# A change to a kernel

A Trainium2 kernel in Tile for eight cores. Each change is traced through the code before it is run; then its result is given, and at the end why.

## The inputs

From the reference program:

~~~python
kernel_name = 'mk_seq_postln_d1_jaxref_r8_99d7b2'
~~~

The reference program's inputs, by name, type and shape, before any split over the cores:

~~~text
L0_attn_x: bfloat16 [32, 256, 128]
L0_attn_qkv_w: bfloat16 [384, 128]
L0_attn_qkv_b: bfloat16 [384]
L0_attn_proj_w: bfloat16 [128, 128]
L0_attn_proj_b: bfloat16 [128]
L0_ffn_ln1_w: bfloat16 [128]
L0_ffn_c_attn_w: bfloat16 [128, 384]
L0_ffn_c_proj_w: bfloat16 [128, 128]
L0_ffn_ln2_w: bfloat16 [128]
L0_ffn_router_w: bfloat16 [128, 8]
L0_ffn_w1: bfloat16 [128, 2048]
L0_ffn_w2: bfloat16 [2048, 128]
~~~

## The kernel

This version passes the check below.

~~~python
import math
import numpy as np
import ml_dtypes
from concourse import mybir
import concourse.bass as bass
BF = mybir.dt.bfloat16
F16 = mybir.dt.float16
F32 = mybir.dt.float32
U32 = mybir.dt.uint32
ALU = mybir.AluOpType
ACTF = mybir.ActivationFunctionType
AX = mybir.AxisListType
NB = 4
SC = 1.0 / math.sqrt(8.0)
EPS = 1e-5
def input_shard_spec():
    return {"L0_attn_x": (("core_a", "core_b", "hbm"), None, None)}
def _consts():
    bf = ml_dtypes.bfloat16
    c = {}
    perm = np.zeros((128, 256), np.float32)
    perm[:, :128] = np.eye(128)
    for i in range(64):
        perm[2 * i + 1, 128 + 2 * i] = -1.0
        perm[2 * i, 128 + 2 * i + 1] = 1.0
    pos = np.arange(256, dtype=np.float64)
    inv = 1.0 / 10000.0 ** (np.arange(0, 8, 2) / 8.0)
    ang = pos[:, None] * inv[None, :]
    cos = np.repeat(np.cos(ang), 2, axis=1)
    sin = np.repeat(np.sin(ang), 2, axis=1)
    cs = np.stack([cos[:, ::1], sin[:, ::1]], 1).reshape(2, 128, 16).transpose(1, 0, 2).reshape(128, 32)
    r = np.arange(128)
    mk = np.zeros((128, 6), np.float32)
    for j in range(2):
        mk[:, j] = (r // 16) % 2 == j
    for j in range(4):
        mk[:, 2 + j] = (r // 8) % 4 == j
    hm = np.zeros((128, 8, 8), np.float32)
    for h in range(8):
        hm[h * 16 : h * 16 + 8, h, :] = 1.0
    iota = np.tile(np.arange(8, dtype=np.float32), (128, 1))
    c["cf"] = np.concatenate([cs, mk, hm.reshape(128, 64), iota], 1).astype(np.float32)
    tri = (r[None, :] >= r[:, None]).astype(np.float32)
    pool = np.zeros((128, 8), np.float32)
    pool[r, r % 8] = 1.0
    ones0 = np.zeros((128, 128), np.float32)
    ones0[0] = 1.0
    c["cb"] = np.concatenate([np.eye(128, dtype=np.float32), perm, ones0], 1).astype(bf)
    c["cb2"] = np.concatenate([np.tile(tri, (1, 4)), pool], 1).astype(bf)
    il = np.zeros((128, 2, 2, 128), np.float16)
    for t in range(2):
        for s in range(2):
            for p in range(128):
                q = 2 * p + s - 128 * t
                if 0 <= q < 128:
                    il[q, t, s, p] = 1.0
    c["ch"] = np.concatenate([np.eye(128, dtype=np.float16), il.reshape(128, 512)], 1)
    return c
def kernel(tc, ins, outs):
    nc = tc.nc
    out = outs[0]
    ins = {k: v[tuple(slice(None) for _ in v.shape)] for k, v in ins.items()}
    x = ins["L0_attn_x"]
    cst = {k: nc.inline_tensor(v, name="c_" + k) for k, v in _consts().items()}
    V, S, G, T, SY = nc.vector, nc.scalar, nc.gpsimd, nc.tensor, nc.sync
    with (
        tc.sbuf_pool(name="const", bufs=1) as cp,
        tc.sbuf_pool(name="pers", bufs=1) as pp,
        tc.sbuf_pool(name="work", bufs=3) as wp,
        tc.sbuf_pool(name="ptile", bufs=6) as ptp,
        tc.sbuf_pool(name="hpool", bufs=6) as hp,
        tc.psum_pool(name="psS", bufs=2) as psS,
        tc.psum_pool(name="psA", bufs=1) as psA,
        tc.psum_pool(name="psM", bufs=2) as psM,
        tc.psum_pool(name="psZ", bufs=1) as psZ,
    ):
        def load(name, ap, shape, dt, eng=SY):
            t = cp.tile(shape, dt, name=name)
            eng.dma_start(out=t[:], in_=ap)
            return t
        xs = pp.tile([128, 8, 128], BF, name="xs")
        xr = x.rearrange("b (t p) c -> p b t c", p=128)
        xsv = xs[:].rearrange("p (b t) c -> p b t c", t=2)
        SY.dma_start(out=xsv[:, 0], in_=xr[:, 0])
        cb = load("cb", cst["cb"][:, :], [128, 512], BF, S)
        qkvw = cp.tile([128, 3, 128], BF, name="qkvw")
        SY.dma_start(out=qkvw[:], in_=ins["L0_attn_qkv_w"].rearrange("(k p) c -> p k c", p=128))
        braw = cp.tile([1, 512], BF, name="braw")
        qkvb = ins["L0_attn_qkv_b"]
        S.dma_start(out=braw[:, 0:384], in_=qkvb.unsqueeze(0))
        cf = load("cf", cst["cf"][:, :], [128, 110], F32, S)
        ch = load("ch", cst["ch"][:, :], [128, 640], F16)
        cb2 = load("cb2", cst["cb2"][:, :], [128, 520], BF)
        SY.dma_start(out=xsv[:, 1:4], in_=xr[:, 1:4])
        ident, perm, ones0 = cb[:, 0:128], cb[:, 128:384], cb[:, 384:512]
        ident16, ilv = ch[:, 0:128], ch[:, 128:640].rearrange("p (t s q) -> p t s q", t=2, s=2)
        csv, mk, hm, iota8 = cf[:, 0:32].rearrange("p (t k d) -> p t k d", t=2, k=2), cf[:, 32:38], cf[:, 38:102], cf[:, 102:110]
        tri, pool8 = cb2[:, 0:512], cb2[:, 512:520]
        bvcol = cp.tile([128, 1], BF, name="bvcol")
        SY.dma_start(out=bvcol[:], in_=qkvb[256:384].unsqueeze(1))
        pw = cp.tile([128, 128], BF, name="pw")
        SY.dma_start(out=pw[:], in_=ins["L0_attn_proj_w"][:, :])
        pbraw = cp.tile([1, 128], BF, name="pbraw")
        SY.dma_start(out=pbraw[:], in_=ins["L0_attn_proj_b"].unsqueeze(0))
        lnw = cp.tile([128, 2], BF, name="lnw")
        SY.dma_start(out=lnw[:, 0:1], in_=ins["L0_ffn_ln1_w"].unsqueeze(1))
        SY.dma_start(out=lnw[:, 1:2], in_=ins["L0_ffn_ln2_w"].unsqueeze(1))
        caw = cp.tile([128, 384], BF, name="caw")
        SY.dma_start(out=caw[:], in_=ins["L0_ffn_c_attn_w"][:, :])
        cpw = cp.tile([128, 128], BF, name="cpw")
        SY.dma_start(out=cpw[:], in_=ins["L0_ffn_c_proj_w"][:, :])
        rtw = cp.tile([128, 8], BF, name="rtw")
        SY.dma_start(out=rtw[:], in_=ins["L0_ffn_router_w"][:, :])
        w1 = cp.tile([128, 2048], BF, name="w1")
        SY.dma_start(out=w1[:], in_=ins["L0_ffn_w1"][:, :])
        w2 = cp.tile([128, 16, 128], BF, name="w2")
        SY.dma_start(out=w2[:], in_=ins["L0_ffn_w2"].rearrange("(k p) c -> p k c", p=128))
        lnwf = cp.tile([128, 2], F32, name="lnwf")
        mhalf = cp.tile([128, 2], F32, name="mhalf")
        econ = cp.tile([128, 2], F32, name="econ")
        caws = cp.tile([128, 384], F16, name="caws")
        w1s = cp.tile([128, 2048], F16, name="w1s")
        rtws = cp.tile([128, 8], F16, name="rtws")
        sh1 = cp.tile([128, 1], F32, name="sh1")
        sh2 = cp.tile([128, 1], F32, name="sh2")
        brow = cp.tile([128, 512], BF, name="brow")
        va = []
        for i in range(8):
            t = pp.tile([128, 2, 16, 9], F16, name=f"va{i}")
            va.append(t)
        rl_all = pp.tile([128, 8, 32], F32, name="rl_all")
        xT = pp.tile([128, 8, 128], BF, name="xT")
        wcat = cp.tile([128, 512], BF, name="wcat")
        wv = cp.tile([128, 128], BF, name="wv")
        pwT = cp.tile([128, 128], F16, name="pwT")
        prow = cp.tile([128, 128], F16, name="prow")
        qka = [pp.tile([128, 2, 32, 16], F16, name=f"qka{i}") for i in range(2)]
        kwa = [pp.tile([128, 2, 16, 16], F16, name=f"kwa{i}") for i in range(2)]
        cna = [pp.tile([128, 2, 16, 16], F16, name=f"cna{i}") for i in range(2)]
        kq1 = [pp.tile([128, 2, 4, 256], F16, name=f"kq1{i}") for i in range(3)]
        kq2 = [pp.tile([128, 4, 256], F16, name=f"kq2{i}") for i in range(4)]
        qms = [pp.tile([128, 2, 2, 256], F16, name=f"qm{i}") for i in range(3)]
        qm2s = [pp.tile([128, 4, 256], F16, name=f"qm2{i}") for i in range(3)]
        x1s = [pp.tile([128, 2, 128], F16, name=f"x1{i}") for i in range(4)]
        xn1T = [pp.tile([128, 2, 128], F16, name=f"xn1T{i}") for i in range(4)]
        xn2T = [pp.tile([128, 2, 128], F16, name=f"xn2T{i}") for i in range(4)]
        z2s = [pp.tile([128, 2, 128], F16, name=f"z2{i}") for i in range(4)]
        gates = [pp.tile([128, 8, 2], F32, name=f"gt{i}") for i in range(4)]
        fins = [pp.tile([128, 2, 128], BF, name=f"fin{i}") for i in range(4)]
        everys = [pp.tile([128, 8, 256], BF, name=f"every{i}") for i in range(4)]
        avs, zps = {}, {}
        def qka_init(i, eng):
            eng.memset(qka[i][:], 0.0)
            eng.memset(qka[i][:, :, 16:32, 8:9], 1.0)
        def rstd(dst, var, n):
            e = wp.tile([128, n], F32, name="rse")
            G.tensor_scalar(out=e[:], in0=var, scalar1=EPS, scalar2=1.0, op0=ALU.add, op1=ALU.mult)
            G.tensor_tensor(out=dst, in0=e[:], in1=mhalf[:, 0:n], op=ALU.pow)
        def prep_late():
            G.memset(prow[:], 0.0)
            G.tensor_copy(out=lnwf[:], in_=lnw[:])
            pt = psM.tile([128, 128], BF, name="m")
            T.transpose(pt[:], pw[:], ident)
            V.tensor_copy(out=pwT[:], in_=pt[:])
            yield
            pt = psM.tile([1, 128], F32, name="m")
            T.matmul(pt[:], lhsT=bvcol[:], rhs=pwT[:], start=True, stop=True)
            V.tensor_tensor(out=prow[0:1, :], in0=pt[:], in1=pbraw[:], op=ALU.add)
            G.tensor_scalar(out=caws[:], in0=caw[:], scalar1=lnwf[:, 0:1], scalar2=1.0, op0=ALU.mult, op1=ALU.mult)
            yield
        def prep_moe():
            G.tensor_scalar(out=rtws[:], in0=rtw[:], scalar1=lnwf[:, 1:2], scalar2=1.0, op0=ALU.mult, op1=ALU.mult)
            for k in range(8):
                G.tensor_scalar(out=w1s[:, 256 * k : 256 * k + 256], in0=w1[:, 256 * k : 256 * k + 256],
                                scalar1=lnwf[:, 1:2], scalar2=1.0, op0=ALU.mult, op1=ALU.mult)
                yield
        def zero(eng, *aps):
            for ap in aps:
                eng.memset(ap, 0.0)
                yield
        def stageA1(b):
            qk, kw, cn, kq, vb = qka[b % 2], kwa[b % 2], cna[b % 2], kq1[b % 3], va[b]
            E = V if b == 0 else G
            copy = S.copy if b < 2 else V.tensor_copy
            pt = psM.tile([128, 2, 128], BF, name="m")
            for t in range(2):
                T.transpose(pt[:, t, :], xs[:, 2 * b + t, :], ident)
            V.tensor_copy(out=xT[:, 2 * b : 2 * b + 2, :], in_=pt[:])
            if b == 0:
                pt = psM.tile([128, 512], F32, name="m")
                for k in range(2):
                    T.matmul(pt[:, 256 * k : 256 * k + 256], lhsT=qkvw[:, k, :], rhs=perm, start=True, stop=True)
                for k in range(2):
                    (V.tensor_copy if k == 0 else S.copy)(
                        out=wcat[:].rearrange("p (s k c) -> p k s c", s=2, k=2)[:, k],
                        in_=pt[:].rearrange("p (k s c) -> p k s c", s=2, k=2)[:, k],
                    )
            yield
            for t in range(2):
                ps = psM.tile([128, 512], F32, name="m")
                T.matmul(ps[:], lhsT=xT[:, 2 * b + t, :], rhs=wcat[:], start=True, stop=False)
                T.matmul(ps[:], lhsT=ones0, rhs=brow[:], start=False, stop=True)
                t1 = wp.tile([128, 32, 8], F32, name="t1")
                t2 = wp.tile([128, 32, 8], F32, name="t2")
                for k, tk in enumerate((t1, t2)):
                    V.tensor_tensor(
                        out=tk[:], in0=ps[:, 256 * k : 256 * k + 256].rearrange("p (h d) -> p h d", d=8),
                        in1=csv[:, t, k, :].unsqueeze(1).to_broadcast([128, 32, 8]), op=ALU.mult)
                E.tensor_tensor(out=qk[:, t, :, 0:8], in0=t1[:], in1=t2[:], op=ALU.add)
                if b > 0:
                    yield
            if b == 0:
                pt = psZ.tile([128, 128], BF, name="z")
                T.transpose(pt[:], qkvw[:, 2, :], ident)
                S.copy(out=wv[:], in_=pt[:])
            kk = qk[:, :, 16:32, 0:8]
            sq = wp.tile([128, 2, 16, 8], F32, name="sq")
            E.tensor_tensor(out=sq[:], in0=kk, in1=kk, op=ALU.mult)
            if b > 0:
                yield
            ps = psM.tile([128, 4, 256], F16, name="m")
            for t in range(2):
                for k in range(4):
                    T.transpose(
                        ps[:, k, 128 * t : 128 * t + 128],
                        qk[:, t, 8 * k : 8 * k + 8, :].rearrange("p h e -> p (h e)"), ident16)
            qkT = wp.tile([128, 4, 256], F16, name="qkT")
            copy(out=qkT[:], in_=ps[:])
            n1 = wp.tile([128, 32], F32, name="n1")
            n2 = wp.tile([128, 32], F32, name="n2")
            n3 = wp.tile([128, 32], F32, name="n3")
            V.tensor_reduce(out=n1[:], in_=sq[:].rearrange("p t h d -> p (t h) d"), axis=AX.X, op=ALU.add)
            V.tensor_tensor(out=n2[:], in0=n1[:], in1=n1[:], op=ALU.mult)
            V.tensor_scalar(out=n3[:], in0=n2[:], scalar1=40000.0, scalar2=None, op0=ALU.add)
            V.reciprocal(out=n3[:], in_=n3[:])
            V.tensor_tensor(out=n2[:], in0=n2[:], in1=n3[:], op=ALU.mult)
            for t in range(2):
                E.tensor_tensor(
                    out=kw[:, t, :, 0:8], in0=qk[:, t, 16:32, 0:8],
                    in1=n2[:, 16 * t : 16 * t + 16].unsqueeze(2).to_broadcast([128, 16, 8]), op=ALU.mult)
            for g in range(4):
                (S.copy if b == 0 else G.tensor_copy)(
                    out=kq[32 * g : 32 * g + 32, :, g, :], in_=qkT[32 * g : 32 * g + 32, 2:4, :])
            yield
            if b > 0:
                yield
            ps = psM.tile([128, 2, 8], F32, name="m")
            for u in range(2):
                for t in range(2):
                    T.matmul(ps[:, u, :], lhsT=kw[:, t, 8 * u : 8 * u + 8, :].rearrange("p h e -> p (h e)"),
                             rhs=pool8, start=(t == 0), stop=(t == 1))
            kg = wp.tile([128, 2, 8, 8], F16, name="kg")
            for u in range(2):
                V.tensor_tensor(
                    out=kg[:, u, :, :], in0=ps[:, u, :].unsqueeze(1).to_broadcast([128, 8, 8]),
                    in1=hm.rearrange("p (h g) -> p h g", g=8), op=ALU.mult)
            if b > 0:
                yield
            ps = psM.tile([128, 2, 2, 64], F32, name="m")
            for t in range(2):
                for u in range(2):
                    T.matmul(ps[:, t, u, :], lhsT=qkT[:, u, 128 * t : 128 * t + 128],
                             rhs=kg[:, u, :, :].rearrange("p h g -> p (h g)"), start=True, stop=True)
            V.tensor_reduce(
                out=cn[:, :, :, 8], in_=ps[:].rearrange("p t u (h g) -> p t (u h) g", g=8),
                axis=AX.X, op=ALU.max, negate=True)
            if b > 0:
                yield
            ps = psM.tile([128, 2, 256], F16, name="m")
            for t in range(2):
                for u in range(2):
                    T.transpose(ps[:, u, 128 * t : 128 * t + 128],
                                cn[:, t, 8 * u : 8 * u + 8, :].rearrange("p h e -> p (h e)"), ident16)
            qc = wp.tile([128, 2, 256], F16, name="qc")
            V.tensor_tensor(out=qc[:], in0=ps[:], in1=qkT[:, 0:2, :], op=ALU.add)
            for j in range(2):
                V.tensor_scalar(out=qms[b % 3][:, :, j, :], in0=qc[:], scalar1=mk[:, j : j + 1], scalar2=None, op0=ALU.mult)
            ps = psM.tile([128, 2, 128], F32, name="m")
            for t in range(2):
                T.matmul(ps[:, t, :], lhsT=xT[:, 2 * b + t, :], rhs=wv[:], start=True, stop=True)
            copy(out=vb[:, :, :, 0:8], in_=ps[:].rearrange("p t (h d) -> p t h d", d=8))
            yield
        def newav(b):
            avs[b] = psA.tile([128, 2, 16, 9], F32, name="av")
        def iterB1(b, i):
            u, g = i // 4, i % 4
            s = psS.tile([128, 2, 512], F32, name="s")
            for kb in range(2):
                T.matmul(s[:, kb, :], lhsT=kq1[b % 3][:, u, g, 128 * kb : 128 * kb + 128],
                         rhs=qms[b % 3][:, u, :, :].rearrange("p j q -> p (j q)"), start=True, stop=True)
            p = ptp.tile([128, 2, 2, 256], BF, name="p")
            S.activation(out=p[:].rearrange("p k j q -> p (k j q)"), in_=s[:].rearrange("p k q -> p (k q)"),
                         func=ACTF.Exp, bias=sh1[:, 0:1], scale=SC)
            def later():
                if i == 0:
                    newav(b)
                av = avs[b]
                for j in range(2):
                    h = 8 * u + 2 * g + j
                    for qb in range(2):
                        for kb in range(2):
                            T.matmul(av[:, qb, h, :], lhsT=p[:, kb, j, 128 * qb : 128 * qb + 128],
                                     rhs=va[b][:, kb, h, :], start=(kb == 0), stop=(kb == 1))
            return later
        def iterB2(b, i):
            g, jp = i // 2, i % 2
            vv, kq = va[4 + b], kq2[b]
            s = psS.tile([128, 1024], F32, name="s")
            q2 = qm2s[b % 3][:, 2 * jp : 2 * jp + 2, :]
            T.matmul(s[:, 0:512].rearrange("p (t j q) -> p t j q", t=2, j=2), lhsT=kq[:, g, 0:128],
                     rhs=q2.rearrange("p j (t q) -> p t j q", t=2), start=True, stop=True)
            T.matmul(s[:, 512:768].rearrange("p (j q) -> p j q", j=2), lhsT=kq[:, g, 128:256],
                     rhs=q2[:, :, 128:256], start=True, stop=True)
            p = ptp.tile([128, 3, 2, 128], BF, name="p")
            S.activation(out=p[:].rearrange("p a j q -> p (a j q)"), in_=s[:, 0:768], func=ACTF.Exp, bias=sh2[:, 0:1], scale=SC)
            if jp == 0:
                V.tensor_tensor(
                    out=p[:, 0:3:2, :, :].rearrange("p a j q -> p a (j q)"),
                    in0=p[:, 0:3:2, :, :].rearrange("p a j q -> p a (j q)"),
                    in1=tri.rearrange("p (a f) -> p a f", a=2), op=ALU.mult)
            else:
                for a in (0, 2):
                    G.affine_select(
                        out=p[:, a, :, :], in_=p[:, a, :, :], pattern=[[0, 2], [1, 128]],
                        compare_op=ALU.is_ge, fill=0.0, base=0, channel_multiplier=-1)
            def later():
                if i == 0:
                    newav(4 + b)
                av = avs[4 + b]
                for j in range(2):
                    h = 4 * g + 2 * jp + j
                    T.matmul(av[:, 0, h, :], lhsT=p[:, 0, j, :], rhs=vv[:, 0, h, :], start=True, stop=True)
                    T.matmul(av[:, 1, h, :], lhsT=p[:, 1, j, :], rhs=vv[:, 0, h, :], start=True, stop=False)
                    T.matmul(av[:, 1, h, :], lhsT=p[:, 2, j, :], rhs=vv[:, 1, h, :], start=False, stop=True)
            return later
        def iterD(b, q):
            xf = xn2T[b][:].rearrange("p t q -> p (t q)")
            s = psS.tile([128, 4, 256], F32, name="s")
            for f in range(4):
                T.matmul(s[:, f, :], lhsT=w1s[:, 128 * (4 * q + f) : 128 * (4 * q + f) + 128], rhs=xf, start=True, stop=True)
            h = hp.tile([128, 4, 256], F16, name="h")
            S.activation(out=h[:].rearrange("p f q -> p (f q)"), in_=s[:].rearrange("p f q -> p (f q)"), func=ACTF.Gelu)
            pr = hp.tile([128, 2, 2, 128], F16, name="pr")
            def later():
                ps = psM.tile([128, 2, 2, 128], F32, name="m")
                for e in range(2):
                    for t in range(2):
                        for f in range(2):
                            T.matmul(ps[:, e, t, :], lhsT=h[:, 2 * e + f, t:256:2],
                                     rhs=w2[:, 4 * q + 2 * e + f, :], start=(f == 0), stop=(f == 1))
                V.tensor_tensor(out=pr[:], in0=ps[:],
                                in1=gates[b][:, 2 * q : 2 * q + 2, :].unsqueeze(3).to_broadcast([128, 2, 2, 128]), op=ALU.mult)
            def last():
                if q == 0:
                    z = psZ.tile([128, 2, 128], F32, name="z") if b % 2 == 1 else psA.tile([128, 2, 128], F32, name="av")
                    zps[b] = z
                    for s2 in range(2):
                        for t in range(2):
                            T.matmul(z[:, s2, :], lhsT=ilv[:, t, s2, :], rhs=z2s[b][:, t, :], start=(t == 0 and s2 == 0), stop=False)
                z = zps[b]
                for e in range(2):
                    T.matmul(z[:].rearrange("p t c -> p (t c)"), lhsT=ident16, rhs=pr[:, e].rearrange("p t c -> p (t c)"),
                             start=False, stop=(q == 3 and e == 1))
            return later, last
        def attn_norm(av, slot, yT):
            rl = rl_all[:, slot, :].rearrange("p (t h) -> p t h", t=2)
            V.reciprocal(out=rl, in_=av[:, :, :, 8])
            y = wp.tile([128, 2, 128], F16, name="y")
            V.tensor_tensor(
                out=y[:].rearrange("p t (h d) -> p (t h) d", d=8),
                in0=av[:].rearrange("p t h d -> p (t h) d")[:, :, 0:8],
                in1=rl_all[:, slot, :].unsqueeze(2).to_broadcast([128, 32, 8]), op=ALU.mult)
            yield
            ps = psM.tile([128, 2, 128], F16, name="m")
            for t in range(2):
                T.transpose(ps[:, t, :], y[:, t, :], ident16)
            V.tensor_copy(out=yT[:], in_=ps[:])
            yield
        def stats(src):
            st = wp.tile([128, 2, 6], F32, name="st")
            mv = wp.tile([128, 2, 2], F32, name="mv")
            for t in range(2):
                V.bn_stats(out=st[:, t, :], in_=src[:, t, :])
            for t in range(2):
                V.bn_aggr(out=mv[:, t, :], in_=st[:, t, :])
            r = wp.tile([128, 2], F32, name="r")
            rstd(r[:], mv[:, :, 1], 2)
            return mv, r
        def norm(dst, src, mv, r):
            for t in range(2):
                V.tensor_scalar(out=dst[:, t, :], in0=src[:, t, :], scalar1=mv[:, t, 0:1], scalar2=r[:, t : t + 1],
                                op0=ALU.subtract, op1=ALU.mult)
        def stageC1(b):
            yT = wp.tile([128, 2, 128], F16, name="yT")
            yield from attn_norm(avs[b], 2 * b, yT)
            z = psZ.tile([128, 2, 128], F32, name="z")
            for t in range(2):
                T.matmul(z[:, t, :], lhsT=yT[:, t, :], rhs=pwT[:], start=True, stop=False)
                T.matmul(z[:, t, :], lhsT=ident, rhs=xs[:, 2 * b + t, :], start=False, stop=False)
                T.matmul(z[:, t, :], lhsT=ones0, rhs=prow[:], start=False, stop=True)
            mv, r = stats(z)
            v2 = wp.tile([128, 2], F32, name="v2")
            G.tensor_tensor(out=v2[:], in0=r[:], in1=r[:], op=ALU.mult)
            G.tensor_tensor(out=v2[:], in0=v2[:], in1=mv[:, :, 1], op=ALU.mult)
            r2 = wp.tile([128, 2], F32, name="r2")
            rstd(r2[:], v2[:], 2)
            yield
            yield
            x1 = x1s[b]
            norm(x1, z, mv, r)
            xn = wp.tile([128, 2, 128], F16, name="xn")
            yield
            for t in range(2):
                V.tensor_scalar(out=xn[:, t, :], in0=x1[:, t, :], scalar1=r2[:, t : t + 1], scalar2=None, op0=ALU.mult)
            yield
            ps = psM.tile([128, 2, 128], F16, name="m")
            for t in range(2):
                T.transpose(ps[:, t, :], xn[:, t, :], ident16)
            xt = xn1T[b]
            V.tensor_copy(out=xt[:], in_=ps[:])
            yield
            xf = xt[:].rearrange("p t q -> p (t q)")
            ps = psM.tile([128, 2, 256], F32, name="m")
            for k in range(2):
                T.matmul(ps[:, k, :], lhsT=caws[:, 128 * k : 128 * k + 128], rhs=xf, start=True, stop=True)
            qk2 = wp.tile([128, 2, 256], F16, name="qk2")
            V.tensor_copy(out=qk2[:], in_=ps[:])
            for g in range(4):
                G.tensor_copy(out=kq2[b][32 * g : 32 * g + 32, g, :], in_=qk2[32 * g : 32 * g + 32, 1, :])
            for j in range(4):
                V.tensor_scalar(out=qm2s[b % 3][:, j, :], in0=qk2[:, 0, :], scalar1=mk[:, 2 + j : 3 + j], scalar2=None, op0=ALU.mult)
            yield
            ps = psM.tile([128, 2, 128], F32, name="m")
            for t in range(2):
                T.matmul(ps[:, t, :], lhsT=xt[:, t, :], rhs=caws[:, 256:384], start=True, stop=True)
            V.tensor_copy(out=va[4 + b][:, :, :, 0:8], in_=ps[:].rearrange("p t (h d) -> p t h d", d=8))
            yield
        def stageC2(b):
            yT = wp.tile([128, 2, 128], F16, name="yT")
            yield from attn_norm(avs[4 + b], 2 * b + 1, yT)
            z = psZ.tile([128, 2, 128], F32, name="z")
            for t in range(2):
                T.matmul(z[:, t, :], lhsT=yT[:, t, :], rhs=cpw[:], start=True, stop=False)
                T.matmul(z[:, t, :], lhsT=ident16, rhs=x1s[b][:, t, :], start=False, stop=True)
            mv, r = stats(z)
            V.tensor_tensor(out=z2s[b][:], in0=z[:], in1=x1s[b][:], op=ALU.add)
            yield
            yield
            xn = wp.tile([128, 2, 128], F16, name="xn")
            norm(xn, z, mv, r)
            yield
            ps = psM.tile([128, 2, 128], F16, name="m")
            for t in range(2):
                T.transpose(ps[:, t, :], xn[:, t, :], ident16)
            xt = xn2T[b]
            V.tensor_copy(out=xt[:], in_=ps[:])
            yield
            ps = psM.tile([128, 2, 8], F32, name="m")
            for t in range(2):
                T.matmul(ps[:, t, :], lhsT=xt[:].rearrange("p t q -> p (t q)")[:, t:256:2], rhs=rtws[:], start=True, stop=True)
            lg = wp.tile([128, 2, 8], F32, name="lg")
            V.tensor_copy(out=lg[:], in_=ps[:])
            mx = wp.tile([128, 2, 8], F32, name="mx")
            ix = wp.tile([128, 2, 8], U32, name="ix")
            for t in range(2):
                V.max(out=mx[:, t, :], in_=lg[:, t, :])
            d = wp.tile([128, 2], F32, name="gd")
            V.tensor_tensor(out=d[:], in0=mx[:, :, 1], in1=mx[:, :, 0], op=ALU.subtract)
            e2 = wp.tile([128, 2], F32, name="ge")
            G.tensor_tensor(out=e2[:], in0=econ[:], in1=d[:], op=ALU.pow)
            for t in range(2):
                V.max_index(out=ix[:, t, :], in_max=mx[:, t, :], in_values=lg[:, t, :])
            ixf = wp.tile([128, 2, 2], F32, name="ixf")
            V.tensor_copy(out=ixf[:], in_=ix[:, :, 0:2])
            yield
            g = wp.tile([128, 2, 2], F32, name="gg")
            g1 = wp.tile([128, 2], F32, name="g1")
            V.tensor_scalar(out=g1[:], in0=e2[:], scalar1=1.0, scalar2=None, op0=ALU.add)
            V.reciprocal(out=g[:, :, 0], in_=g1[:])
            V.tensor_tensor(out=g[:, :, 1], in0=e2[:], in1=g[:, :, 0], op=ALU.mult)
            gt = gates[b]
            gb = wp.tile([128, 8, 2], F32, name="gb")
            for t in range(2):
                G.tensor_scalar(out=gt[:, :, t], in0=iota8, scalar1=ixf[:, t, 0:1], scalar2=g[:, t, 0:1], op0=ALU.is_equal, op1=ALU.mult)
                G.tensor_scalar(out=gb[:, :, t], in0=iota8, scalar1=ixf[:, t, 1:2], scalar2=g[:, t, 1:2], op0=ALU.is_equal, op1=ALU.mult)
            G.tensor_tensor(out=gt[:], in0=gt[:], in1=gb[:], op=ALU.add)
            yield
        def stageE(b):
            mv, r = stats(zps[b])
            yield
            yield
            norm(fins[b], zps[b], mv, r)
            yield
            send(b)
            yield
        def send(b):
            every, fin = everys[b], fins[b]
            with tc.collective(replica_groups=[list(range(8))], shared_outs=[every[:]], sems=1) as cc:
                (recv,) = cc.sems
                cc.remote_dma_broadcast_einops(
                    every[:], fin[:].rearrange("p t c -> p (t c)"), remote_sem=recv, repeat="R p f -> S p R f")
                cc.wait_inc(recv, 16, acquire=[every[:]])
        def store(b):
            ov = out[:, :, :].rearrange("(r b) (p t) c -> b p r (t c)", b=NB, t=2)
            SY.dma_start(out=ov[b, :, 0:4], in_=everys[b][:, 0:4])
            SY.dma_start(out=ov[b, :, 4:8], in_=everys[b][:, 4:8])
        ET = mybir.EngineType
        with tc.manual_schedule(engines={ET.PE, ET.Activation, ET.DVE, ET.Pool}):
            G.memset(brow[:], 0.0)
            qka_init(0, V)
            G.memset(kwa[0][:], 0.0)
            G.memset(cna[0][:], 0.0)
            V.memset(kq1[0][:], 0.0)
            G.memset(sh1[:], -25.0)
            G.memset(sh2[:], -20.0)
            G.memset(mhalf[:], -0.5)
            G.memset(econ[:], math.e)
            for i in range(4):
                G.memset(va[i][:, :, :, 8:9], 1.0)
            S.copy(out=brow[0:1, 0:256], in_=braw[:, 0:256])
            S.mul(out=brow[0:1, 256:512:2], in_=braw[:, 1:256:2], mul=-1.0)
            S.copy(out=brow[0:1, 257:512:2], in_=braw[:, 0:256:2])
            qka_init(1, G)
            G.memset(kwa[1][:], 0.0)
            G.memset(cna[1][:], 0.0)
            a0, a1 = stageA1(0), stageA1(1)
            next(a0)
            next(a0)
            G.memset(kq1[1][:], 0.0)
            for _ in a0:
                next(a1, None)
            stream = [("B1", b, i) for b in range(4) for i in range(8)]
            stream += [("B2", b, i) for b in range(4) for i in range(8)]
            stream += [("D", b, i) for b in range(4) for i in range(4)]
            starts = {0: [a1, zero(G, kq1[2][:]), prep_late()], 1: [stageA1(2)], 6: [prep_moe()], 9: [stageA1(3)],
                      14: [zero(G, *(kq2[i][:] for i in range(4)))]}
            for b in range(4):
                starts.setdefault(8 * b + 10, []).append(stageC1(b))
                starts.setdefault(42 + 8 * b, []).append(stageC2(b))
                starts.setdefault(64 + 4 * b + 7, []).append(stageE(b))
            for i in range(4, 8):
                G.memset(va[i][:, :, :, 8:9], 1.0)
            due, active = {}, []
            it = 0
            while it < len(stream) or active or any(k >= it for k in due) or any(k >= it for k in starts):
                if it < len(stream):
                    kind, b, i = stream[it]
                    if kind == "D":
                        l1, l2 = iterD(b, i)
                        due.setdefault(it + 2, []).append(l1)
                        due.setdefault(it + 3, []).append(l2)
                    else:
                        l = (iterB1 if kind == "B1" else iterB2)(b, i)
                        due.setdefault(it + (3 if i == 0 else 2), []).append(l)
                for f in due.pop(it, []):
                    f()
                active += starts.pop(it, [])
                for g in list(active):
                    try:
                        next(g)
                    except StopIteration:
                        active.remove(g)
                it += 1
        for b in range(NB):
            store(b)
~~~

## The check

Each version is built for the chip and then run in the instruction-level simulator with its race detector on. The run must end, and the outputs must be finite and agree with the reference within bounds. A version can fail by a data race, a semaphore race, a deadlock, NaN or inf, wrong values, a read of memory that it has not written, or a refusal by the build. The simulator fills memory that was never written with NaN and refuses most reads of bytes that still belong to an earlier tile. Tile gives a tile its slot at its first write; tiles of one tag take their slots in the order in which the code first writes them, while other ready work may be reordered; a deadlock over slots is found when the kernel is built.

## Change 1, to the kernel above

~~~diff
--- before.py
+++ after.py
@@ -218,6 +218,7 @@
             E.tensor_tensor(out=sq[:], in0=kk, in1=kk, op=ALU.mult)
             if b > 0:
                 yield
+                yield
             ps = psM.tile([128, 4, 256], F16, name="m")
             for t in range(2):
                 for k in range(4):
@@ -229,6 +230,8 @@
             n1 = wp.tile([128, 32], F32, name="n1")
             n2 = wp.tile([128, 32], F32, name="n2")
             n3 = wp.tile([128, 32], F32, name="n3")
+            if b > 0:
+                yield
             V.tensor_reduce(out=n1[:], in_=sq[:].rearrange("p t h d -> p (t h) d"), axis=AX.X, op=ALU.add)
             V.tensor_tensor(out=n2[:], in0=n1[:], in1=n1[:], op=ALU.mult)
             V.tensor_scalar(out=n3[:], in0=n2[:], scalar1=40000.0, scalar2=None, op0=ALU.add)
@@ -239,7 +242,7 @@
                     out=kw[:, t, :, 0:8], in0=qk[:, t, 16:32, 0:8],
                     in1=n2[:, 16 * t : 16 * t + 16].unsqueeze(2).to_broadcast([128, 16, 8]), op=ALU.mult)
             for g in range(4):
-                (S.copy if b == 0 else G.tensor_copy)(
+                (S.copy if b == 0 else V.tensor_copy)(
                     out=kq[32 * g : 32 * g + 32, :, g, :], in_=qkT[32 * g : 32 * g + 32, 2:4, :])
             yield
             if b > 0:
@@ -350,6 +353,7 @@
                                      rhs=w2[:, 4 * q + 2 * e + f, :], start=(f == 0), stop=(f == 1))
                 V.tensor_tensor(out=pr[:], in0=ps[:],
                                 in1=gates[b][:, 2 * q : 2 * q + 2, :].unsqueeze(3).to_broadcast([128, 2, 2, 128]), op=ALU.mult)
+                V.tensor_tensor(out=pr[:, 0], in0=pr[:, 0], in1=pr[:, 1], op=ALU.add)
             def last():
                 if q == 0:
                     z = psZ.tile([128, 2, 128], F32, name="z") if b % 2 == 1 else psA.tile([128, 2, 128], F32, name="av")
@@ -358,9 +362,8 @@
                         for t in range(2):
                             T.matmul(z[:, s2, :], lhsT=ilv[:, t, s2, :], rhs=z2s[b][:, t, :], start=(t == 0 and s2 == 0), stop=False)
                 z = zps[b]
-                for e in range(2):
-                    T.matmul(z[:].rearrange("p t c -> p (t c)"), lhsT=ident16, rhs=pr[:, e].rearrange("p t c -> p (t c)"),
-                             start=False, stop=(q == 3 and e == 1))
+                T.matmul(z[:].rearrange("p t c -> p (t c)"), lhsT=ident16, rhs=pr[:, 0].rearrange("p t c -> p (t c)"),
+                         start=False, stop=(q == 3))
             return later, last
         def attn_norm(av, slot, yT):
             rl = rl_all[:, slot, :].rearrange("p (t h) -> p t h", t=2)
@@ -406,9 +409,12 @@
             rstd(r2[:], v2[:], 2)
             yield
             yield
+            yield
             x1 = x1s[b]
             norm(x1, z, mv, r)
             xn = wp.tile([128, 2, 128], F16, name="xn")
+            yield
+            yield
             yield
             for t in range(2):
                 V.tensor_scalar(out=xn[:, t, :], in0=x1[:, t, :], scalar1=r2[:, t : t + 1], scalar2=None, op0=ALU.mult)
@@ -426,7 +432,7 @@
             qk2 = wp.tile([128, 2, 256], F16, name="qk2")
             V.tensor_copy(out=qk2[:], in_=ps[:])
             for g in range(4):
-                G.tensor_copy(out=kq2[b][32 * g : 32 * g + 32, g, :], in_=qk2[32 * g : 32 * g + 32, 1, :])
+                V.tensor_copy(out=kq2[b][32 * g : 32 * g + 32, g, :], in_=qk2[32 * g : 32 * g + 32, 1, :])
             for j in range(4):
                 V.tensor_scalar(out=qm2s[b % 3][:, j, :], in0=qk2[:, 0, :], scalar1=mk[:, 2 + j : 3 + j], scalar2=None, op0=ALU.mult)
             yield
@@ -444,6 +450,7 @@
                 T.matmul(z[:, t, :], lhsT=ident16, rhs=x1s[b][:, t, :], start=False, stop=True)
             mv, r = stats(z)
             V.tensor_tensor(out=z2s[b][:], in0=z[:], in1=x1s[b][:], op=ALU.add)
+            yield
             yield
             yield
             xn = wp.tile([128, 2, 128], F16, name="xn")
@@ -473,6 +480,8 @@
             ixf = wp.tile([128, 2, 2], F32, name="ixf")
             V.tensor_copy(out=ixf[:], in_=ix[:, :, 0:2])
             yield
+            if b < 3:
+                yield
             g = wp.tile([128, 2, 2], F32, name="gg")
             g1 = wp.tile([128, 2], F32, name="g1")
             V.tensor_scalar(out=g1[:], in0=e2[:], scalar1=1.0, scalar2=None, op0=ALU.add)
@@ -537,7 +546,7 @@
             for b in range(4):
                 starts.setdefault(8 * b + 10, []).append(stageC1(b))
                 starts.setdefault(42 + 8 * b, []).append(stageC2(b))
-                starts.setdefault(64 + 4 * b + 7, []).append(stageE(b))
+                starts.setdefault(64 + 4 * b + 8, []).append(stageE(b))
             for i in range(4, 8):
                 G.memset(va[i][:, :, :, 8:9], 1.0)
             due, active = {}, []
@@ -548,7 +557,7 @@
                     if kind == "D":
                         l1, l2 = iterD(b, i)
                         due.setdefault(it + 2, []).append(l1)
-                        due.setdefault(it + 3, []).append(l2)
+                        due.setdefault(it + 4, []).append(l2)
                     else:
                         l = (iterB1 if kind == "B1" else iterB2)(b, i)
                         due.setdefault(it + (3 if i == 0 else 2), []).append(l)
~~~

### Trace

1. Hunks in order.
 - `stageA1`, b>0: one extra yield after `sq`, and one before the `n1` reduce. This moves the writes of `kw`, `kq1`, `kg`, `cn`, `qms` and `va` later.
 - `stageA1`: the `kq` copies for b>0 go from Pool to DVE (SBUF `qkT` to `kq1`).
 - `iterD`: DVE adds `pr[:, 1]` into `pr[:, 0]`, and one identity matmul replaces two into the z bank.
 - `stageC1`: one extra yield before `norm` and two after it. The `kq2` copies go to DVE.
 - `stageC2`: one extra yield before `norm`, and one for b<3 before the gate arithmetic.
 - Driver: `stageE` starts at `64 + 4 * b + 8`, and `l2` is due at `it + 4`.

2. Frame for the trips. In one trip the loop emits the stream entry first, then `due`, then adds `starts`, then does `next(g)` once per active generator. Under `manual_schedule`, order on the four engines is the emission order. A consumer emitted before its producer therefore reads what was there earlier.

3. Segments of `stageA1` for b>0 after the change:
 - 1: `xT`; 2: t=0; 3: t=1; 4: `sq`; 5: empty.
 - 6: transposes and `qkT`; 7: reduce, `kw`, `kq`; 8: empty.
 - 9: `kg`; 10: `cn`; 11: `qc`, `qms`, `va`.
 Before the change there were nine, with `qms` written in segment 9.

4. How far is `a1` before the loop? For b=0 the yields are three: after `wcat`, after the `kq` copies, and the last one, because every other yield is under `if b > 0`. Two `next(a0)` calls use the first two. `for _ in a0: next(a1, None)` then sees one yield, so `a1` runs segment 1 only.

5. `a1` in the loop. `starts[0]` adds it at it=0, and it runs segment 2 in that same trip. Segment n therefore runs at it = n-2: segment 6 at 4, segment 7 at 5, segment 10 at 8, segment 11 at 9. Under the old count, segment 9 ran at it=7.

6. Does `iterB1(1, 0)` come after that? The stream holds eight entries for b=0, so index 8 is ("B1", 1, 0). At it=8 it emits `rhs=qms[b % 3][:, u, :, :]`, that is `qms[1]`, before any `next(g)` of trip 8. The write `V.tensor_scalar(out=qms[b % 3][:, :, j, :]` for b=1 is in segment 11, at it=9. At it=9 `iterB1(1, 1)` is also emitted before the generators advance. Two stream entries thus read `qms[1]` ahead of its write.

7. Might anything else have filled `qms[1]`? The driver memsets `qka`, `kwa`, `cna`, `kq1`, `kq2` and the `va` ones columns, but no line memsets `qms`. `stageA1(0)` writes `qms[0]`. `stageA1(2)` writes `qms[2]`, and starts at it=1, so its segment 11 is at it=11. `stageA1(3)` writes `qms[0]`. At it=8 `qms[1]` has no writer at all. The old schedule wrote it at it=7, one trip ahead, so two added yields exceed the slack by one trip. The PE matmul of trip 8 therefore reads unwritten SBUF bytes. Tile adds no wait for this read, since such a wait of Tile's would need a producer emitted earlier.

8. `kq1[1]` for b=1: written at it=5 and read at it=8, in order. `va[1]` is written at it=9, and its first `later` runs at 8+3=11, also in order. Only `qms[1]` is early.

9. Later batches. `stageA1(2)` ends at it=11 and its use begins at 16. `stageA1(3)` runs from 9 to 19 and its use begins at 24. It writes `qms[0]` at 19, after the last b=0 read at it=7. Both keep room.

10. `stageC1` now has twelve segments: 1 and 2 `attn_norm`, 3 z and stats, 4 and 5 empty, 6 `norm`, 7 and 8 empty, 9 `xn`, 10 `xn1T`, 11 `kq2` and `qm2s`, 12 `va`. For b=0, started at 10, segment 11 is at 20; the `kq2` zeroing runs at 14 to 17 and the first `iterB2` is at 32. For b=3, started at 34, segment 11 is at 44; `qm2s[0]` was last read by B2 b=0 at 39, and b=3 is consumed from 56. Order holds.

11. psZ with one slot: `stageC2(3)` starts at 66, writes z at 68 and does `norm` in segment 6, at 71. D b=1 begins at 68, and its first `last` is at 72, which takes "z" after that read. Its `xn2T[3]` is written at 72 and its gates at 74, ahead of D b=3 at 76 and its `later` at 78.

12. psA: D b=0 takes "av" at 68, after `attn_norm` of `avs[7]` at 66. Its last matmul is at 67+4=71. `stageE(0)` starts at 72 and normalises at 74, and D b=2 takes the slot at 76. The `stageE` shift matches the `l2` shift.

13. `pr` add on DVE: both inputs are SBUF fp16 over 128 partitions, so both start in one quadrant. The output equals in0 exactly. The preceding DVE write of `pr` is a same-engine read-after-write; the Trainium skill says DRAIN alone does not make that safe, but Tile generates the semaphores from the tracked access. `stop=(q == 3)` marks the sole final matmul. `hp` has six slots per tag, and `pr` lives four trips, so the slots suffice.

14. DVE copies on quadrants 32*g read and write the same start partition, SBUF to SBUF, with one tensor input each. They are legal.

15. Weighing. The one fault is the `qms[1]` read at trip 8, fixed by emission order and thus certain. It should surface as a read of memory never written. The forecast is a failure by an unwritten read.

Verdict before the run: it reads memory that it has not written, or goes out of bounds (chance of passing: 3 in 100).

### Result

The version read memory that it had not written, or went out of bounds.

~~~text
concourse.bass_interp.WorkerFailure: Worker process crashed during simulation: 1 (exit code 1), 2 (exit code 1), 3 (exit code 1), 4 (exit code 1), 5 (exit code 1), 6 (exit code 1), 7 (exit code 1), 8 (exit code 1)
Worker 1 raised RuntimeError: Attempt to read data for sbuf tensor qm1_192 (id: 59) accessed memory that's uninitialized
(The other workers' errors are in this exception's `raised`, and on stderr.)
~~~

## Trying a fix

Step 6 found this fault: `qm1_192` is `qms[1]`, which `iterB1(1, 0)` reads in trip 8 while segment 11 writes it in trip 9. The two yields added under `if b > 0` are one too many for b=1; restricting both to b>1 puts the write in trip 7.

~~~diff
--- before.py
+++ after.py
@@ -219,4 +219,5 @@
             if b > 0:
                 yield
+            if b > 1:
                 yield
             ps = psM.tile([128, 4, 256], F16, name="m")
@@ -231,5 +232,5 @@
             n2 = wp.tile([128, 32], F32, name="n2")
             n3 = wp.tile([128, 32], F32, name="n3")
-            if b > 0:
+            if b > 1:
                 yield
             V.tensor_reduce(out=n1[:], in_=sq[:].rearrange("p t h d -> p (t h) d"), axis=AX.X, op=ALU.add)
~~~

For b=1 the generator again has nine segments, so `qms[1]` is written in trip 7 and first read in trip 8. Batches 2 and 3 keep eleven segments and finish in trips 11 and 19, before trips 16 and 24. No tile or slot is added. The shifted `stageC1`, `stageC2`, `stageE` and `last` orders were recounted and hold; a hidden slot or race fault there is the remaining risk, and a small one. Chance of passing: 93 in 100.

The patched version passed the check.

The run confirms the repaired order in the simulator (it was not run on a chip). The patch cures the fault and gives up both added yields for b=1. The try's "one too many for b=1" is false: with one kept, the write falls in trip 8, after that trip's matmul. By this count both hunks are needed, though neither was run alone. Two more `next(a1, None)` calls before the loop could serve instead, untested.

## Why change 1 failed

The rule that decides it comes from the driver loop: a trip emits its stream entry before `next(g)`, so a write in the trip of its first reader is already late. Before the change the write came one trip ahead, the latest that works, so there was no slack. A chip would be harmed (not run): its matmuls would take whatever bytes lay in SBUF, giving wrong scores in batch 1.

The trace in hindsight. Steps 3 to 6 and the search for another writer in step 7 decided it, and these hold. Step 7's count of the room does not: "two added yields exceed the slack by one trip". The slack was zero, so they exceed it by two trips, and the tries' cause carried this slip on.

Step 13 says "`pr` lives four trips". The slot is given at the first write, in `later` at it+2, and the last read is at it+4, so it is held over a two-trip gap. Neither slip touches the finding.

The trace named no second fault. The patched version keeps the `pr` add, the DVE copies and the C1, C2 and E timing, so the doubts closed in steps 9 to 14 are settled for the check.

To carry over. When yields are added to a generator that a trip loop advances, recount the trip of its last write for each batch, including steps taken before the loop. Then compare it with the trip that first reads the buffer, noting which of the two is emitted first within a trip.
